# A change to a kernel

A Trainium2 kernel in raw Bass. Each change is traced through the code before it is run; then its result is given, and at the end why.

## The inputs

From the reference program:

~~~python
kernel_name = 'mk_perceiver_d2_seqx_r2_0c2e60'
~~~

The reference program's inputs, by name, type and shape:

~~~text
x: float32 [4, 128, 512]
ctx_1024: float32 [4, 2048, 512]
L0_xattn_Wq: float32 [512, 512]
L0_xattn_bq: float32 [512]
L0_xattn_Wk: float32 [512, 512]
L0_xattn_bk: float32 [512]
L0_xattn_Wv: float32 [512, 512]
L0_xattn_bv: float32 [512]
L0_xattn_Wo: float32 [512, 512]
L0_xattn_bo: float32 [512]
L0_attn_W_in: float32 [2320, 512]
L0_attn_conv_w: float32 [1280, 4]
L0_attn_conv_b: float32 [1280]
L0_attn_dt_bias: float32 [16]
L0_attn_A_log: float32 [16]
L0_attn_D_param: float32 [16]
L0_attn_norm_w: float32 [1024]
L0_attn_W_out: float32 [512, 1024]
L0_ffn_gate_w: float32 [8, 512]
L0_ffn_gate_b: float32 [8]
L0_ffn_expert_bias: float32 [8]
L0_ffn_w1: float32 [8, 512, 2048]
L0_ffn_b1: float32 [8, 2048]
L0_ffn_w2: float32 [8, 2048, 512]
L0_ffn_b2: float32 [8, 512]
L1_xattn_w_q: float32 [512, 512]
L1_xattn_b_q: float32 [512]
L1_xattn_w_kv: float32 [512, 1024]
L1_xattn_b_kv: float32 [1024]
L1_xattn_w_out: float32 [512, 512]
L1_xattn_b_out: float32 [512]
L1_attn_Wq: float32 [512, 512]
L1_attn_bq: float32 [512]
L1_attn_Wk: float32 [512, 512]
L1_attn_bk: float32 [512]
L1_attn_Wv: float32 [512, 512]
L1_attn_bv: float32 [512]
L1_attn_Wo: float32 [512, 512]
L1_attn_bo: float32 [512]
L1_ffn_gate_w: float32 [8, 512]
L1_ffn_w_gate: float32 [8, 256, 512]
L1_ffn_w_up: float32 [8, 256, 512]
L1_ffn_w_down: float32 [8, 512, 256]
~~~

## The kernel

This version passes the check below. Parts that the changes do not touch are left out, as marked.

~~~python
from contextlib import ExitStack
import math
import concourse.bass as bass
from concourse import mybir
F32 = mybir.dt.float32
ALU = mybir.AluOpType
ACT = mybir.ActivationFunctionType
AX = mybir.AxisListType
P = 128
B = 4
T = B * P
D = 512
# ... lines 13 to 20 left out
DI = 1024
NS = 128
HD = 64
CB = (DI + 2 * NS) // P
TAPS = 4
# ... lines 26 to 34 left out
EPS = 1e-5
COL = {}
_n = 0
for _name, _w in (("bq0", 4), ("bk0", 4), ("bq1", 4), ("bk1", 4), ("bv1x", 4), ("bq2", 4), ("bk2", 4),
                  ("conv_w", CB * TAPS), ("conv_b", CB),
# ... lines 40 to 45 left out
for _name, _w in (("bo0", D), ("bv1", D), ("bo1", D), ("bv2", D), ("bo2", D),
                  ("norm_w", DI), ("d_param", DI), ("dt_bias", H), ("a_log", H),
# ... lines 48 to 72 left out
    def wait_read(self, eng, key):
        eng.wait_ge(self.read[self.reader[key]], self.count[key])
    def signal(self, key):
        return self.read[self.reader[key]]
def build(nc, a, out):
    ctx = ExitStack()
    with ctx:
        def sb(name, shape):
            return ctx.enter_context(nc.sbuf_tensor(name, shape, F32))
        def sem(name):
            return ctx.enter_context(nc.semaphore(name))
# ... lines 84 to 88 left out
        X = sb("X", [P, B, D])
# ... lines 90 to 95 left out
        stats = sb("stats", [P, B, 6])
        mv = sb("mv", [P, B, 2])
        small = sb("small", [P, 8, B])
# ... lines 99 to 153 left out
        w_zdt = part(0, KD, DI + H)
        w_xbc = part(9, KD, CB * P)
        w_out = part(19, DI // P, D)
        wo0 = part(27, KD, D)
        pre = part(27, CB, B * (P + TAPS - 1))
        conv = part(38, CB, T)
        zsil = part(48, B, DI)
        sig = part(56, 4, D)
        dtx = part(0, B, DI)
        xD = part(9, B, DI)
# ... lines 164 to 166 left out
        gated = part(48, B, DI)
        gT = part(38, DI // P, T)
        xtok = part(60, B, DI)
        sqj = part(36, DI)
# ... lines 171 to 186 left out
        vt = part(33, B, D)
        v2 = part(33, B, 2 * D)
        sc = part(41, 4, 4 * P)
        pr = part(56, 4, 4 * P)
        prT = part(60, 4, 4 * P)
        o1 = part(64, B, D)
        wg = [part(at, KD, I1) for at in (17, 48)]
        wu = [part(at, KD, I1) for at in (19, 50)]
        wd = [part(at, IB, D) for at in (21, 52)]
        sgF = part(25, IB, P)
        huF = part(26, IB, P)
        ps = ctx.enter_context(nc.psum_tensor("ps", [P, 8, 512], F32))
        def col(name, i=0):
            return cols[:, COL[name][0] + i:COL[name][0] + i + 1]
        def row(name):
            return rows[:, ROW[name][0]:ROW[name][1]]
        consts_made = sem("consts_made")
        consts_loaded = sem("consts_loaded")
        x_loaded = sem("x_loaded")
# ... lines 206 to 213 stand in the diff
        s3 = [sem("s3_ready"), sem("s3_act"), sem("s3_dve")]
        ctx_loaded = [sem(f"ctx_loaded{j}") for j in range(NZB)]
        ctx_split = sem("ctx_split")
        ctx_summed = sem("ctx_summed")
        w_loaded = sem("w_loaded")
        w_split = sem("w_split")
        masks_made = sem("masks_made")
        pool_step = sem("pool_step")
        q_ready = sem("q_ready")
        q_hi_made = sem("q_hi_made")
        q_rest_made = sem("q_rest_made")
        w_hi_made = sem("w_hi_made")
        ctx_hi_made = sem("ctx_hi_made")
        kv_tile = sem("kv_tile")
        kv_hi = sem("kv_hi")
        kv_read = sem("kv_read")
        scores_ready = sem("scores_ready")
        max_part = sem("max_part")
        max_ready = sem("max_ready")
# ... lines 233 to 242 left out
        conv_sig = sem("conv_sig")
        conv_acc = sem("conv_acc")
        conv_ready = sem("conv_ready")
        pad_zero = sem("pad_zero")
        dt_step_act = sem("dt_step_act")
        dt_in = sem("dt_in")
# ... lines 249 to 251 left out
        sq_ready = sem("sq_ready")
# ... lines 253 to 293 left out
        plan2 += [(("xbc", m), "act") for m in range(CB)]
# ... lines 295 to 307 left out
        tiles2 = Tiles(s2, plan2)
# ... lines 309 to 339 left out
        def _(sp):
# ... lines 341 to 343 left out
            sp.dma_start(X[:], a["x"].rearrange("b p d -> p b d")).then_inc(x_loaded, 16)
# ... lines 345 to 400 left out
            sp.dma_start(out.rearrange("b p d -> p b d"), X[:]).then_inc(stored, 16)
            sp.wait_ge(stored, 16)
        @block.gpsimd
        def _(pool):
# ... lines 405 to 440 left out
            def batch_splits(b, last):
                for g in range(G):
# ... lines 443 to 447 left out
                    elif not last or g < G - 1:
# ... lines 449 to 453 left out
                batch_splits(b, False)
            batch_splits(B - 1, True)
            pool.wait_ge(o_written, B * G + 2)
            near_diagonal(upper[:], 1.0, ALU.is_ge, 0.0, [[1, P]], -1, masks_made, 1)
            near_diagonal(later[:], 1.0, ALU.is_gt, 0.0, [[-1, P]], 1, masks_made, 3)
            near_diagonal(causal[:], 0.0, ALU.is_gt, -MASK, [[0, 4], [-1, P]], 1, masks_made, 5)
            pool.memset(ones[:], 1.0).then_inc(masks_made, 1)
            pool.iota(count[:], [[1, P]], base=0, channel_multiplier=0, allow_small_or_imprecise_dtypes=True)\
                .then_inc(masks_made, 1)
            pool.iota(own[:], [[0, 8]], base=0, channel_multiplier=1, allow_small_or_imprecise_dtypes=True)\
                .then_inc(masks_made, 1)
            pool.wait_ge(tiles2.ready, tiles2.number[("o0", B - 1)] + 1)
            pool.memset(pre.rearrange("p m (b t) -> p m b t", b=B)[:, :, :, 0:TAPS - 1], 0.0)\
                .then_inc(pad_zero, 1)
        @block.scalar
        def _(act):
            steps = [0]
            def step(ins):
# ... lines 472 to 481 stand in the diff
            def turn_read_one(tiles, st, dst, b):
                tiles.wait_ready(act, (st, "turn", b))
# ... lines 484 to 490 stand in the diff
            turn_read(tiles1, "n0", xnT0)
            act.wait_ge(consts_loaded, 32)
            def k_rounded(tile, g, j):
                act.wait_ge(kv_tile, tile + 1)
                act.activation(KT_hi[g % 2][:, j * ZB:(j + 1) * ZB], ps[:, 7], ACT.Identity, bias=col("bk0", g))\
                   .then_inc(kv_hi, 1)
            def exps(s, i):
                act.wait_ge(max_ready, s + 1)
                act.wait_ge(turned, 4 * s + 4)
                for c in range(2):
                    act.activation(probs[:, c * 1024:(c + 1) * 1024],
                                   ps[:, 2 * c:2 * c + 2].rearrange("p a z -> p (a z)"), ACT.Exp,
                                   bias=negmax[:, i % 2, 0:1], accum_out=rsum[:, (i // 4) % 2, i % 4, c:c + 1])\
                       .then_inc(probs_ready, 1)
            def probs_read(s, q):
                act.wait_ge(turned, 4 * s + (q + 1 + 4))
                act.activation(probsT[:, q], ps[:, 4].rearrange("p (c q) -> p c q", c=4), ACT.Copy)\
                   .then_inc(probsT_read["act"], 1)
# ... lines 509 to 516 left out
                if project:
                    k_rounded(tile, (i // 4 + 1) % G, i % 4)
                if more_context and 10 <= i <= 13:
                    context_rounded(b + 1, 2 * (i - 10) + 1)
                if before:
                    probs_read(s - 1, 2)
                if scores:
                    exps(s, i)
                if more_context and 9 <= i <= 12:
                    context_rounded(b + 1, 2 * (i - 9))
            for n in range(2 * NZB):
                context_rounded(0, n)
            for j in range(NZB):
                k_rounded(3 * j, 0, j)
            head(0, 0, PROLOGUE, before=False, more_context=False)
            with act.Fori(0, B - 1) as b:
                for i in range(1, H + 1):
                    head(b * H + i, i, b * 2 * H + (PROLOGUE + tiles_before(i)), b)
            for i in range(1, H + 1):
# ... lines 536 to 549 stand in the diff
            act.activation(dts[:, 4], dts[:, 3], ACT.Ln).then_inc(dt_step_act, 1)
            act.activation(rinv[:, 0], row("a_log"), ACT.Exp).then_inc(dt_step_act, 1)
            for n, (b, f) in enumerate([(b, f) for b in range(B) for f in range(2)]):
# ... lines 553 to 566 stand in the diff
                    act.activation(xtok[:, b, f * 512:(f + 1) * 512], ps[:, tiles2.bank(("xt", b, f))],
                                   ACT.Copy).then_inc(tiles2.read["act"], 1)
            for n, (b, q) in enumerate(SEG):
                tiles2.wait_ready(act, ("seg", b, q))
                if n >= 4:
                    tiles2.wait_ready(act, ("y", b - 1, 1))
                act.activation(decay[:, n % 4], ps[:, tiles2.bank(("seg", b, q))], ACT.Exp)\
                   .then_inc(tiles2.read["act"], 1)
            for b in range(B):
# ... lines 576 to 591 stand in the diff
            def tile_tokens(l, t):
                act.wait_ge(gathered[l], t + 1)
                act.activation(xg, ps[:, 3].rearrange("p (k s) -> p k s", k=KD), ACT.Copy).then_inc(xg_ready[l], 1)
            tile_tokens(0, 0)
            with act.Fori(0, TILES) as t:
                for q in range(4):
                    act.wait_ge(h_quarter, t * 4 + q + 1)
                    act.wait_ge(quarter_done, t * 4 + q + 3)
                    for m in range(4):
                        ins = act.activation(hT[q % 2][:, m], ps[:, q % 2, m * P:(m + 1) * P], ACT.Relu,
                                             bias=w1q[q][:, KD * FQ + m:KD * FQ + m + 1])
# ... lines 603 to 609 stand in the diff
                    act.activation(kT[:, m], ps[:, tiles3.bank(("k" + st, m))], ACT.Identity,
                                   bias=col(kbias, m)).then_inc(tiles3.read["act"], 1)
                if st == "3":
                    tiles3.wait_ready(act, "row0")
                    for m in range(G):
                        ins = act.activation(row0v[:, m], ps[:, tiles3.bank("row0"), m * B:(m + 1) * B],
                                             ACT.Identity, bias=col("bv1x", m), scale=1.0 / Z)
                    ins.then_inc(tiles3.read["act"], 1)
                base = 0 if st == "3" else B * G
                for scored, turned_, _ in attention_steps():
                    for b, r in scored:
                        n = b * 4 + r
                        act.wait_ge(sm_scaled, base + n + 1)
                        if n >= 4:
                            tiles3.wait_ready(act, ("t" + st, b - 1, r))
                            if st == "4":
                                act.wait_ge(sm_probs, n - 3)
                        if st == "3":
                            if r == 0 and b >= 2:
                                tiles3.wait_read(act, ("pv3", b - 2, 0))
                            for g in range(G):
                                h = 4 * g + r
                                ins = act.activation(pr[:, n % 4, g * P:(g + 1) * P], sc[:, n % 4, g * P:(g + 1) * P],
                                                     ACT.Exp, bias=row_max[:, 1, n % 4, g:g + 1],
                                                     accum_out=sums[:, b % 2, 0, h:h + 1])
                            ins.then_inc(sm_exp, 1)
                        else:
                            bank = tiles3.bank(("s4", b, r))
                            for g in range(G):
                                ins = act.activation(pr[:, n % 4, g * P:(g + 1) * P], ps[:, bank, g * P:(g + 1) * P],
                                                     ACT.Exp, bias=row_max[:, 1, n % 4, g:g + 1])
                            ins.then_inc(tiles3.read["act"], 1)
                    for b, r in turned_:
                        tiles3.wait_ready(act, ("t" + st, b, r))
                        if b >= 1:
                            tiles3.wait_ready(act, ("pv" + st, b - 1, 0 if st == "3" else 1))
                        act.activation(prT[:, r], ps[:, tiles3.bank(("t" + st, b, r))], ACT.Copy)\
                           .then_inc(tiles3.read["act"], 1)
                for b in range(B):
                    turn_read_one(tiles3, "a" + st, xnT, b)
                    if st == "3":
                        tiles3.wait_read(act, ("a3", "turn", b))
                        act.activation(xnT[:, :, b * P:b * P + 1], row0v[:, :, b:b + 1], ACT.Copy)\
                           .then_inc(row0_written, 1)
# ... lines 654 to 660 stand in the diff
            def gate(t):
                act.wait_ge(gu_tile, t * 2 + 1)
                act.wait_ge(hu_ready, t + 1)
                act.activation(sgF, ps[:, 0, 0:IB * P].rearrange("p (m s) -> p m s", m=IB), ACT.Sigmoid)\
                   .then_inc(g_sig, 1)
                tile_tokens(1, t + 1)
            tile_tokens(1, 0)
            with act.Fori(0, TILES // 2) as i:
                for n in range(2):
                    gate(i * 2 + n)
            gate(TILES - 1)
        @block.vector
        def _(dve):
            steps = [0]
            def step(ins):
                steps[0] += 1
                ins.then_inc(dve_step, 1)
                dve.wait_ge(dve_step, steps[0])
            def last_step(ins):
                steps[0] += 1
                ins.then_inc(dve_step, 1)
            def newton(v, r, t):
                step(dve.tensor_tensor(t, v, r, ALU.mult))
# ... lines 684 to 699 stand in the diff
            def add_output(tiles, st, bias=None):
                if bias is not None:
                    for b in range(B):
                        ins = dve.tensor_tensor(X[:, b], X[:, b], row(bias), ALU.add)
                    step(ins)
                for b in range(B):
# ... lines 706 to 712 stand in the diff
            for n in range(2):
                dve.wait_ge(w_hi_made, n + 1)
                dve.tensor_tensor(w_lo[:, n], w_raw[:, n], w_hi[:, n].bitcast(F32), ALU.subtract).then_inc(w_split, 1)
            dve.wait_ge(consts_loaded, 32)
            for m in range(G):
                tiles1.wait_ready(dve, ("q0", m))
                dve.tensor_scalar(xn[:, :, m * P:(m + 1) * P],
                                  ps[:, tiles1.bank(("q0", m))].rearrange("p (b t) -> p b t", b=B), col("bq0", m), QSCALE,
                                  ALU.add, ALU.mult).then_inc(tiles1.read["dve"], 1)
            tiles1.wait_read(dve, ("q0", G - 1))
            def k_rest(k, g, j):
                dve.wait_ge(kv_hi, k + 1)
                o = slice(j * ZB, (j + 1) * ZB)
                dve.scalar_tensor_tensor(KT_lo[g % 2][:, o], ps[:, 7], col("bk0", g), KT_hi[g % 2][:, o].bitcast(F32),
                                         ALU.add, ALU.subtract).then_inc(kv_read, 1)
            def v_read(tile, v, pair):
                dve.wait_ge(kv_tile, tile + 1)
                dve.tensor_tensor(V[pair][:, 2 * v:2 * v + 2], ps[:, 7].rearrange("p (c d) -> p c d", c=2),
                                  bv0[:, pair * 2 * P:(pair + 1) * 2 * P].unsqueeze(1).to_broadcast([P, 2, 2 * P]),
                                  ALU.add).then_inc(kv_read, 1)
            def context_sum(batch, n):
# ... lines 734 to 737 left out
                dve.tensor_reduce(dst, ctx_raw[:, j, k], AX.X, ALU.add).then_inc(ctx_summed, 1)
# ... lines 739 to 750 left out
            def group_output(n, g, batch):
# ... lines 752 to 755 left out
                own(dve.tensor_tensor(osum[:, 0], rsum[:, g % 2, :, 0], rsum[:, g % 2, :, 1], ALU.add), 1)
                own(dve.tensor_scalar(osum[:, 1], osum[:, 0], 1e-10, None, ALU.add), 2)
# ... lines 758 to 775 left out
                    context_sum(b + 1, 2 * (i - 9))
                if values:
                    for k, v in enumerate(value_tiles(i)[0]):
                        v_read(tile + (1 + k), v, value_tiles(i)[1])
                if before and i % 4 == 0:
                    group_output(b * G + (i // 4 - 1), i // 4 - 1, b)
            for n in range(2 * NZB):
                context_sum(0, n)
            for j in range(NZB):
                k_rest(j, 0, j)
                v_read(3 * j + 1, 2 * j, 0)
                v_read(3 * j + 2, 2 * j + 1, 0)
            head(0, 0, PROLOGUE, before=False, more_context=False)
            with dve.Fori(0, B - 1) as b:
                for i in range(1, H + 1):
                    head(b * H + i, i, b * 2 * H + (PROLOGUE + tiles_before(i)), b)
            for i in range(1, H + 1):
                head((B - 1) * H + i, i, (B - 1) * 2 * H + PROLOGUE + tiles_before(i), B - 1, scores=i < H,
                     project=i < H - G, values=i < 8, more_context=False)
# ... lines 795 to 801 stand in the diff
                                  row("dt_bias"), ALU.add).then_inc(tiles2.read["dve"], 1)
            tiles2.wait_read(dve, ("dt", B - 1))
            step(dve.tensor_scalar(dts[:, 8], dts[:, 0], -1.0, None, ALU.mult))
            dve.tensor_tensor(dts[:, 1], dts[:, 0], dts[:, 8], ALU.max).then_inc(dt_in, 1)
            dve.wait_ge(dt_step_act, 1)
            dve.tensor_scalar(dts[:, 3], dts[:, 2], 1.0, None, ALU.add).then_inc(dt_in, 1)
            dve.wait_ge(dt_in, 2)
            step(dve.tensor_scalar(dts[:, 5], dts[:, 3], -1.0, None, ALU.add))
            step(dve.tensor_scalar(dts[:, 6], dts[:, 5], 0.0, None, ALU.is_equal))
            dve.wait_ge(dt_step_act, 3)
            step(dve.tensor_tensor(dts[:, 5], dts[:, 5], dts[:, 6], ALU.add))
            step(dve.tensor_tensor(dts[:, 7], dts[:, 4], dts[:, 6], ALU.add))
            step(dve.reciprocal(dts[:, 6], dts[:, 5]))
            step(dve.tensor_tensor(dts[:, 7], dts[:, 7], dts[:, 2], ALU.mult))
            step(dve.tensor_tensor(dts[:, 7], dts[:, 7], dts[:, 6], ALU.mult))
            step(dve.scalar_tensor_tensor(dts[:, 8], dts[:, 0], 0.0, dts[:, 7], ALU.max, ALU.add))
            for b in range(B):
                ins = dve.scalar_tensor_tensor(dts[:, 9, b * H:(b + 1) * H], dts[:, 8, b * H:(b + 1) * H], -1.0,
                                               rinv[:, 0], ALU.mult, ALU.mult)
            step(ins)
            for n, (b, f) in enumerate([(b, f) for b in range(B) for f in range(2)]):
# ... lines 823 to 844 stand in the diff
                                  xtok[:, b].rearrange("p (h d) -> p h d", h=H),
                                  dts[:, 8, b * H:(b + 1) * H].unsqueeze(2).to_broadcast([P, H, HD]),
                                  ALU.mult).then_inc(dtx_ready, 1)
                last_step(dve.tensor_tensor(xD[:, b], xtok[:, b], row("d_param"), ALU.mult))
            for b in range(B):
                tiles2.wait_ready(dve, ("gt", b))
                dve.tensor_tensor(GT[:, b], ps[:, tiles2.bank(("gt", b)), 0:P], upper[:], ALU.mult)\
                   .then_inc(tiles2.read["dve"], 1)
            tiles2.wait_read(dve, ("gt", B - 1))
            dve.wait_ge(dve_step, steps[0])
            def segments(n):
                b, q = SEG[n]
                if n >= 4:
                    tiles2.wait_ready(dve, ("seg",) + SEG[n - 4])
                o = b * H + q * 4
                dve.tensor_tensor(seg[:, n % 4].rearrange("p (h j) -> p h j", h=4),
                                  later[:].unsqueeze(1).to_broadcast([P, 4, P]),
                                  dts[:, 9, o:o + 4].unsqueeze(2).to_broadcast([P, 4, P]),
                                  ALU.mult).then_inc(seg_ready, 1)
            def weights(n):
                b, q = SEG[n]
                tiles2.wait_read(dve, ("seg", b, q))
                d4 = decay[:, n % 4].rearrange("p (h i) -> p h i", h=4)
                dve.tensor_tensor(d4, d4, GT[:, b].unsqueeze(1).to_broadcast([P, 4, P]), ALU.mult)\
                   .then_inc(mat_ready, 1)
            for n in range(4):
                segments(n)
            for b in range(B):
                for q in range(4):
                    weights(b * 4 + q)
                    if b < B - 1:
                        segments((b + 1) * 4 + q)
                for f in range(2):
                    o = slice(f * 512, (f + 1) * 512)
                    tiles2.wait_ready(dve, ("y", b, f))
                    ins = dve.tensor_tensor(xD[:, b, o], ps[:, tiles2.bank(("y", b, f))], xD[:, b, o], ALU.add)
                    ins.then_inc(tiles2.read["dve"], 1)
# ... lines 882 to 895 stand in the diff
                    o = slice(b * E, (b + 1) * E)
                    src = ps[:, tiles.bank((st, b)), 0:E]
                    if bias:
                        ins = dve.tensor_tensor(gat[:, 0, o], src, row("gate_b"), ALU.add)
                    else:
                        ins = dve.tensor_copy(gat[:, 0, o], src)
                    ins.then_inc(tiles.read["dve"], 1)
                tiles.wait_read(dve, (st, B - 1))
                if bias:
                    for b in range(B):
                        o = slice(b * E, (b + 1) * E)
                        ins = dve.tensor_tensor(gat[:, 0, o], gat[:, 0, o], row("expert_b"), ALU.add)
                    step(ins)
                def view(i):
                    return gat[:, i].rearrange("p (b e) -> p b e", b=B)
                step(dve.tensor_reduce(topv[:, 0], view(0), AX.X, ALU.max))
                step(dve.tensor_tensor(view(2), view(0), topv[:, 0].unsqueeze(2).to_broadcast([P, B, E]),
                                       ALU.is_equal))
                step(dve.tensor_tensor(view(3), view(2), ramp8[:].unsqueeze(1).to_broadcast([P, B, E]), ALU.mult))
                step(dve.tensor_reduce(topv[:, 2], view(3), AX.X, ALU.max))
# ... lines 916 to 918 left out
            def route_tokens(tiles, l):
# ... lines 920 to 929 left out
                for m in range(2, MORE + 1):
                    step(dve.scalar_tensor_tensor(extra, tokens, float(m * P), extra, ALU.is_gt, ALU.add))
                step(dve.tensor_copy(route[:, 2, E:2 * E], extra))
                for at, d in ((2, 1), (3, 2), (2, 4)):
                    step(dve.tensor_tensor(route[:, 5 - at, E:2 * E], route[:, at, E:2 * E],
                                           route[:, at, E - d:2 * E - d], ALU.add))
# ... lines 936 to 939 left out
                step(dve.tensor_reduce(expert[:, 0:MORE], v, AX.X, ALU.add))
# ... lines 941 to 943 left out
                step(dve.scalar_tensor_tensor(jump, jump, -1.0, ramp8[:], ALU.add, ALU.add))
# ... lines 945 to 947 left out
                dve.scalar_tensor_tensor(rank[:, 1], rank[:, 0], float(P), R, ALU.mult, ALU.add)\
# ... lines 949 to 951 left out
                step(dve.tensor_reduce(slot[:], rank[:, 0], AX.X, ALU.add))
                step(dve.tensor_scalar(slot[:], slot[:], E * P - 1.0, None, ALU.add))
# ... lines 954 to 969 left out
            def next_pick(l, t):
                dve.wait_ge(gathered[l], t + 1)
                dve.wait_ge(pick_ready[l], t + 1)
                dve.tensor_scalar(slot[:], slot[:], -float(P), None, ALU.add).then_inc(tile_step[l], 1)
                dve.wait_ge(tile_step[l], t * 2 + 1)
                pick_tile(l)
            def tile_output(l, t):
                dve.wait_ge(combined[l], t + 1)
                dve.tensor_copy(y_tile, ps[:, 2]).then_inc(y_written[l], 1)
                dve.wait_ge(combined[l], t + 2)
                dve.wait_ge(put_ready[l], t + 1)
                dve.tensor_scalar(own[:, 0:1], own[:, 0:1], float(P), None, ALU.add).then_inc(tile_step[l], 1)
                dve.wait_ge(tile_step[l], t * 2 + 2)
                put_tile(l)
            first_tile(tiles2, 0)
            with dve.Fori(0, TILES) as t:
                next_pick(0, t)
                dve.wait_ge(quarter_done, t * 4 + 8)
                tile_output(0, t)
            for b in range(B):
# ... lines 990 to 996 stand in the diff
                                      1.0 if st == "3" else QSCALE, ALU.add, ALU.mult)\
                       .then_inc(tiles3.read["dve"], 1)
                S4 = lambda v: v.rearrange("p (h z) -> p h z", h=4)
                def heads(v):
                    return v.rearrange("p (h d) -> p h d", h=H)
                def halves(b, n):
                    return v2[:, b].rearrange("p (h n d) -> p h n d", h=H, n=2)[:, :, n]
                for b in range(B):
                    tiles3.wait_ready(dve, ("v" + st, b))
                    dst = heads(vt[:, b]) if st == "3" else halves(b, 0)
                    dve.tensor_tensor(dst, heads(ps[:, tiles3.bank(("v" + st, b))]), heads(row(vbias)), ALU.add)\
                       .then_inc(tiles3.read["dve"], 1)
                if st == "4":
                    tiles3.wait_read(dve, ("v4", B - 1))
                    for b in range(B):
                        ins = dve.tensor_copy(halves(b, 1), halves(b, 0))
                    step(ins)
                    for b in range(B):
# ... lines 1015 to 1021 left out
                def score_maxima(b, r):
# ... lines 1023 to 1027 left out
                    if st == "3":
                        dve.tensor_tensor(S4(sc[:, n % 4]), src, causal[:], ALU.add).then_inc(tiles3.read["dve"], 1)
                        src = S4(sc[:, n % 4])
                        tiles3.wait_read(dve, ("s3", b, r))
                    step(dve.tensor_reduce(row_max[:, 0, n % 4], src, AX.X, ALU.max))
                    dve.tensor_scalar(row_max[:, 1, n % 4], row_max[:, 0, n % 4], -1.0, None, ALU.mult)\
                       .then_inc(sm_scaled, 1)
                def score_sums(b, r):
# ... lines 1036 to 1038 left out
                    step(dve.tensor_reduce(some, S4(pr[:, n % 4])[:, :, 1:P], AX.X, ALU.add))
                    dve.tensor_tensor(all_, some, S4(pr[:, n % 4])[:, :, 0], ALU.add).then_inc(sm_probs, 1)
                def outputs(b):
# ... lines 1042 to 1059 left out
                        tiles3.wait_ready(dve, ("pv4", b, f))
                        src = ps[:, tiles3.bank(("pv4", b, f))].rearrange("p (h n d) -> p h n d", h=8, n=2)
                        for n, dst, factor in ((0, o1, 2), (1, xn, 3)):
                            ins = dve.tensor_tensor(dst[:, b, o].rearrange("p (h d) -> p h d", h=8), src[:, :, n],
                                                    rinv[:, factor, hs].unsqueeze(2).to_broadcast([P, 8, DK]), ALU.mult)
                        ins.then_inc(tiles3.read["dve"], 1)
                    tiles3.wait_read(dve, ("pv4", b, 1))
                    dve.tensor_tensor(xn[:, b], xn[:, b], o1[:, b], ALU.add).then_inc(attn_ready, 1)
                for n in range(LAST):
                    if n < 4 * B:
                        score_maxima(n // 4, n % 4)
                    if st == "4" and 1 <= n <= 4 * B:
                        score_sums((n - 1) // 4, (n - 1) % 4)
                    for b in range(B):
                        if n == 4 * b + 4 + LAG:
                            outputs(b)
                add_output(tiles3, "o" + st, obias)
            step(dve.tensor_reduce(csum[:].rearrange("p k b -> p b k"),
                                   csum_blk[:].rearrange("p (b n) k -> p b k n", b=B), AX.X, ALU.add))
# ... lines 1079 to 1085 stand in the diff
            step(dve.tensor_scalar(own[:, 0:1], own[:, 0:1], -float(TILES * P), None, ALU.add))
            route_tokens(tiles3, 1)
            def small_expert(t):
                next_pick(1, t)
                dve.wait_ge(g_sig, t + 1)
                dve.wait_ge(down_done, t + 2)
                dve.tensor_tensor(huF, ps[:, 0, 0:IB * P].rearrange("p (m s) -> p m s", m=IB), sgF, ALU.mult)\
                   .then_inc(hu_step, 1)
                dve.wait_ge(hu_step, t + 1)
                dve.wait_ge(gu_tile, t * 2 + 2)
                dve.tensor_tensor(huF, huF, ps[:, 1, 0:IB * P].rearrange("p (m s) -> p m s", m=IB), ALU.mult)\
                   .then_inc(hu_ready, 1)
                dve.wait_ge(down_done, t + 3)
                tile_output(1, t)
            first_tile(tiles3, 1)
            with dve.Fori(0, TILES // 2) as i:
                for n in range(2):
                    small_expert(i * 2 + n)
            small_expert(TILES - 1)
            for b in range(B):
                dve.tensor_copy(X[:, b], ps[:, 4 + b]).then_inc(y_added, 1)
        @block.tensor
        def _(pe):
# ... lines 1109 to 1245 left out
            for m in range(CB):
                by_channel(tiles2, ("xbc", m), w_xbc, m, xnT)
            for b in range(B):
                by_token(tiles2, ("dt", b), xnT, b, w_zdt, DI, DI + H)
# ... lines 1250 to 1252 left out
            for b in range(B):
                for f in range(2):
                    key = ("xt", b, f)
                    pe.wait_ge(conv_ready, 4 * f + 4)
                    tiles2.wait_free(pe, key)
                    for c in range(4):
                        ins = pe.transpose(ps[:, tiles2.bank(key), c * P:(c + 1) * P],
                                           conv[:, 4 * f + c, b * P:(b + 1) * P], ident[:])
                    ins.then_inc(tiles2.ready, 1)
            pe.wait_ge(conv_ready, CB)
            for b in range(B):
                tiles2.wait_free(pe, ("gt", b))
                pe.matmul(ps[:, tiles2.bank(("gt", b)), 0:P], conv[:, CB - 2, b * P:(b + 1) * P],
                          conv[:, CB - 1, b * P:(b + 1) * P], start=True, stop=True).then_inc(tiles2.ready, 1)
# ... lines 1267 to 1294 left out
            for b in range(B):
                tiles2.wait_read(pe, ("gturn", b, 1))
                by_token(tiles2, ("mo", b), gT, b, w_out, 0, D, chunks=DI // P)
# ... lines 1298 to 1358 left out
            for b in range(B):
                pe.matmul(ps[:, 4 + b], ident[:], X[:, b], start=True, stop=False)
# ... lines 1361 to 1371 left out
            def small_attention(st, norm, wq, wk, wv, wo, kvT):
                turn(tiles3, "n" + st, xn, lambda b: pe.wait_ge(xn_ready[norm], b + 1))
# ... lines 1374 to 1446 left out
            for b in range(B):
                pe.matmul(ps[:, 4 + b], ident[:], X[:, b], start=True, stop=True)
# ... lines 1449 to 1475 left out
def kernel(**inputs):
# ... lines 1477 to 1484 left out
    d_xbc, d_dt = DI, DI + CB * P
    arrays = {
# ... lines 1487 to 1494 left out
        "w_zdt": _chunks(np.concatenate([w_in[:, :DI], w_in[:, d_dt:]], axis=1)),
# ... lines 1496 to 1508 left out
    conv_w = v["L0_attn_conv_w"].reshape(CB, P, TAPS).transpose(1, 0, 2).reshape(P, CB * TAPS)
    gates = [v[n].T.reshape(KD, P, E).transpose(1, 0, 2).reshape(P, KD * E) for n in ("L0_ffn_gate_w", "L1_ffn_gate_w")]
    arrays["cols"] = np.concatenate([
        _cols(v["L0_xattn_bq"]), _cols(v["L0_xattn_bk"]), _cols(v["L1_xattn_b_q"]), _cols(kvb[:D]), _cols(kvb[D:]),
        _cols(v["L1_attn_bq"]), _cols(v["L1_attn_bk"]), conv_w, _cols(v["L0_attn_conv_b"]),
# ... lines 1514 to 1527 left out
~~~

## The check

Each version is built for the chip and then run in the instruction-level simulator with its race detector on. The run must end, and the outputs must be finite and agree with the reference within bounds. A version can fail by a data race, a semaphore race, a deadlock, NaN or inf, wrong values, a read of memory that it has not written, or a refusal by the build. The simulator fills memory that was never written with NaN and refuses most reads of bytes that still belong to an earlier tile.

## Change 1, to the kernel above

~~~diff
--- before.py
+++ after.py
@@ -206,8 +206,6 @@
         w0_loaded = sem("w0_loaded")
         act_step = sem("act_step")
         dve_step = sem("dve_step")
-        var_ready = [sem(f"var_ready{n}") for n in range(6)]
-        rstd_guess = [sem(f"rstd_guess{n}") for n in range(6)]
         xn_ready = [sem(f"xn_ready{n}") for n in range(6)]
         s1 = [sem("s1_ready"), sem("s1_act"), sem("s1_dve")]
         s2 = [sem("s2_ready"), sem("s2_act"), sem("s2_dve")]
@@ -472,10 +470,6 @@
                 steps[0] += 1
                 ins.then_inc(act_step, 1)
                 act.wait_ge(act_step, steps[0])
-            def rstd_start(n):
-                act.wait_ge(var_ready[n], 1)
-                step(act.activation(small[:, 1], small[:, 0], ACT.Ln))
-                act.activation(small[:, 1], small[:, 1], ACT.Exp, scale=-0.5).then_inc(rstd_guess[n], 1)
             def turn_read(tiles, st, dst):
                 for b in range(B):
                     turn_read_one(tiles, st, dst, b)
@@ -484,7 +478,6 @@
                 act.activation(dst[:, :, b * P:(b + 1) * P],
                                ps[:, tiles.bank((st, "turn", b))].rearrange("p (k t) -> p k t", k=KD),
                                ACT.Copy).then_inc(tiles.read["act"], 1)
-            rstd_start(0)
             act.wait_ge(w_loaded, 16)
             for n in range(2):
                 act.activation(w_hi[:, n], w_raw[:, n], ACT.Copy).then_inc(w_hi_made, 1)
@@ -536,14 +529,22 @@
                 head((B - 1) * H + i, i, (B - 1) * 2 * H + PROLOGUE + tiles_before(i), scores=i < H, project=i < H - G,
                      more_context=False)
             turn_read(tiles2, "a0", xnT)
-            rstd_start(1)
             turn_read(tiles2, "n1", xnT)
             act.wait_ge(pad_zero, 1)
             preb = pre.rearrange("p m (b t) -> p m b t", b=B)
+            def conv_sigmoid(m):
+                act.wait_ge(conv_acc, m + 1)
+                if m >= 4:
+                    act.wait_ge(conv_ready, m - 3)
+                act.activation(sig[:, m % 4], conv[:, m], ACT.Sigmoid).then_inc(conv_sig, 1)
             for m in range(CB):
                 tiles2.wait_ready(act, ("xbc", m))
                 act.activation(preb[:, m, :, TAPS - 1:], ps[:, tiles2.bank(("xbc", m))].rearrange("p (b t) -> p b t", b=B),
                                ACT.Copy).then_inc(tiles2.read["act"], 1)
+                if m >= 2:
+                    conv_sigmoid(m - 2)
+            conv_sigmoid(CB - 2)
+            conv_sigmoid(CB - 1)
             act.wait_ge(dt_in, 1)
             act.activation(dts[:, 2], dts[:, 1], ACT.Exp, scale=-1.0).then_inc(dt_step_act, 1)
             act.wait_ge(dt_in, 2)
@@ -553,14 +554,9 @@
                 tiles2.wait_ready(act, ("z", b, f))
                 if n >= 4:
                     tiles2.wait_read(act, ("z", (n - 4) // 2, (n - 4) % 2))
+                else:
+                    act.wait_ge(conv_ready, CB)
                 act.activation(sig[:, n % 4], ps[:, tiles2.bank(("z", b, f))], ACT.Sigmoid).then_inc(z_sig, 1)
-            for m in range(CB):
-                act.wait_ge(conv_acc, m + 1)
-                if m >= 4:
-                    act.wait_ge(conv_ready, m - 3)
-                elif m == 0:
-                    tiles2.wait_read(act, ("z", B - 1, 1))
-                act.activation(sig[:, m % 4], conv[:, m], ACT.Sigmoid).then_inc(conv_sig, 1)
             for b in range(B):
                 for f in range(2):
                     tiles2.wait_ready(act, ("xt", b, f))
@@ -576,16 +572,12 @@
                 act.wait_ge(gated_ready, b + 1)
                 step(act.activation(sqj, gated[:, b], ACT.Square, accum_out=small[:, 4, b:b + 1]))
             act.sem_inc(sq_ready, 1)
-            act.wait_ge(dt_in, 3)
-            step(act.activation(small[:, 6], small[:, 5], ACT.Ln))
-            act.activation(small[:, 6], small[:, 6], ACT.Exp, scale=-0.5).then_inc(sq_ready, 1)
             for b in range(B):
                 for f in range(2):
                     tiles2.wait_ready(act, ("gturn", b, f))
                     act.activation(gT[:, 4 * f:4 * f + 4, b * P:(b + 1) * P],
                                    ps[:, tiles2.bank(("gturn", b, f))].rearrange("p (k t) -> p k t", k=4),
                                    ACT.Copy).then_inc(tiles2.read["act"], 1)
-            rstd_start(2)
             turn_read(tiles2, "n2", xnT)
             tiles2.wait_ready(act, "oneT")
             act.activation(onehotT, ps[0:E, tiles2.bank("oneT")], ACT.Copy).then_inc(tiles2.read["act"], 1)
@@ -603,7 +595,6 @@
                     ins.then_inc(h_written, 1)
                 tile_tokens(0, t + 1)
             def small_attention(st, norm, kbias, wait_w):
-                rstd_start(norm)
                 turn_read(tiles3, "n" + st, xnT)
                 for m in range(G):
                     tiles3.wait_ready(act, ("k" + st, m))
@@ -654,7 +645,6 @@
             row0v = small[:, 4:8]
             small_attention("3", 3, "bk1", 9)
             small_attention("4", 4, "bk2", 9)
-            rstd_start(5)
             turn_read(tiles3, "n5", xnT)
             act.wait_ge(choice_ready, 1)
             act.activation(topv[:, 1], topv[:, 0], ACT.Sigmoid).then_inc(choice_ready, 1)
@@ -684,16 +674,19 @@
                 step(dve.tensor_tensor(t, t, r, ALU.mult))
                 step(dve.tensor_scalar(t, t, -0.5, 1.5, ALU.mult, ALU.add))
                 step(dve.tensor_tensor(r, r, t, ALU.mult))
-            def layernorm(n):
-                for b in range(B):
-                    ins = dve.bn_stats(stats[:, b], X[:, b])
-                step(ins)
+            def rsqrt(v, r, t):
+                step(dve.tensor_scalar(r, v, 1.0, -0.5, ALU.mult, ALU.add))
+                newton(v, r, t)
+            def layernorm(n, with_stats=True):
+                if with_stats:
+                    for b in range(B):
+                        ins = dve.bn_stats(stats[:, b], X[:, b])
+                    step(ins)
                 for b in range(B):
                     ins = dve.bn_aggr(mv[:, b], stats[:, b])
                 step(ins)
-                dve.tensor_scalar(small[:, 0], mv[:, :, 1], EPS, None, ALU.add).then_inc(var_ready[n], 1)
-                dve.wait_ge(rstd_guess[n], 1)
-                newton(small[:, 0], small[:, 1], small[:, 2])
+                step(dve.tensor_scalar(small[:, 0], mv[:, :, 1], EPS, None, ALU.add))
+                rsqrt(small[:, 0], small[:, 1], small[:, 2])
                 for b in range(B):
                     dve.tensor_scalar(xn[:, b], X[:, b], mv[:, b, 0:1], small[:, 1, b:b + 1],
                                       ALU.subtract, ALU.mult).then_inc(xn_ready[n], 1)
@@ -706,7 +699,11 @@
                     tiles.wait_ready(dve, (st, b))
                     ins = dve.tensor_tensor(X[:, b], ps[:, tiles.bank((st, b))], X[:, b], ALU.add)
                     ins.then_inc(tiles.read["dve"], 1)
+                    if b >= 1:
+                        tiles.wait_read(dve, (st, b - 1))
+                        dve.bn_stats(stats[:, b - 1], X[:, b - 1])
                 tiles.wait_read(dve, (st, B - 1))
+                step(dve.bn_stats(stats[:, B - 1], X[:, B - 1]))
             dve.wait_ge(consts_made, 8)
             dve.wait_ge(x_loaded, 16)
             layernorm(0)
@@ -795,7 +792,25 @@
             dve.wait_ge(rows_loaded, 16)
             dve.wait_ge(masks_made, 9)
             add_output(tiles2, "o0", "bo0")
-            layernorm(1)
+            layernorm(1, with_stats=False)
+            preb = pre.rearrange("p m (b t) -> p m b t", b=B)
+            def silu(m):
+                dve.wait_ge(conv_sig, m + 1)
+                dve.tensor_tensor(conv[:, m], conv[:, m], sig[:, m % 4], ALU.mult).then_inc(conv_ready, 1)
+            for m in range(CB):
+                cm = conv[:, m].rearrange("p (b t) -> p b t", b=B)
+                tiles2.wait_read(dve, ("xbc", m))
+                step(dve.tensor_scalar(cm, preb[:, m, :, 0:P], col("conv_w", m * TAPS), col("conv_b", m),
+                                       ALU.mult, ALU.add))
+                for k in range(1, TAPS):
+                    ins = dve.scalar_tensor_tensor(cm, preb[:, m, :, k:k + P], col("conv_w", m * TAPS + k), cm,
+                                                   ALU.mult, ALU.add)
+                    if k < TAPS - 1:
+                        step(ins)
+                ins.then_inc(conv_acc, 1)
+                if m >= 1:
+                    silu(m - 1)
+            silu(CB - 1)
             for b in range(B):
                 tiles2.wait_ready(dve, ("dt", b))
                 dve.tensor_tensor(dts[:, 0, b * H:(b + 1) * H], ps[:, tiles2.bank(("dt", b)), 0:H],
@@ -823,22 +838,6 @@
                 dve.wait_ge(z_sig, n + 1)
                 dve.tensor_tensor(zsil[:, b, f * 512:(f + 1) * 512], ps[:, tiles2.bank(("z", b, f))],
                                   sig[:, n % 4], ALU.mult).then_inc(tiles2.read["dve"], 1)
-            preb = pre.rearrange("p m (b t) -> p m b t", b=B)
-            def silu(m):
-                dve.wait_ge(conv_sig, m + 1)
-                dve.tensor_tensor(conv[:, m], conv[:, m], sig[:, m % 4], ALU.mult).then_inc(conv_ready, 1)
-            for m in range(CB):
-                cm = conv[:, m].rearrange("p (b t) -> p b t", b=B)
-                if m == 0:
-                    tiles2.wait_read(dve, ("xbc", CB - 1))
-                step(dve.tensor_scalar(cm, preb[:, m, :, 0:P], col("conv_w", m * TAPS), None, ALU.mult))
-                for k in range(1, TAPS):
-                    step(dve.scalar_tensor_tensor(cm, preb[:, m, :, k:k + P], col("conv_w", m * TAPS + k), cm,
-                                                  ALU.mult, ALU.add))
-                dve.tensor_scalar(cm, cm, col("conv_b", m), None, ALU.add).then_inc(conv_acc, 1)
-                if m >= 1:
-                    silu(m - 1)
-            silu(CB - 1)
             for b in range(B):
                 tiles2.wait_read(dve, ("xt", b, 1))
                 dve.tensor_tensor(dtx[:, b].rearrange("p (h d) -> p h d", h=H),
@@ -882,14 +881,13 @@
                 tiles2.wait_read(dve, ("y", b, 1))
                 dve.tensor_tensor(gated[:, b], xD[:, b], zsil[:, b], ALU.mult).then_inc(gated_ready, 1)
             dve.wait_ge(sq_ready, 1)
-            dve.tensor_scalar(small[:, 5], small[:, 4], 1.0 / DI, EPS, ALU.mult, ALU.add).then_inc(dt_in, 1)
-            dve.wait_ge(sq_ready, 2)
-            newton(small[:, 5], small[:, 6], small[:, 7])
+            step(dve.tensor_scalar(small[:, 5], small[:, 4], 1.0 / DI, EPS, ALU.mult, ALU.add))
+            rsqrt(small[:, 5], small[:, 6], small[:, 7])
             for b in range(B):
                 dve.scalar_tensor_tensor(gated[:, b], gated[:, b], small[:, 6, b:b + 1], row("norm_w"),
                                          ALU.mult, ALU.mult).then_inc(gated_ready, 1)
             add_output(tiles2, "mo")
-            layernorm(2)
+            layernorm(2, with_stats=False)
             def gating(tiles, st, bias):
                 for b in range(B):
                     tiles.wait_ready(dve, (st, b))
@@ -990,7 +988,7 @@
                 dve.tensor_copy(X[:, b], ps[:, 4 + b]).then_inc(y_added, 1)
             dve.wait_ge(y_added, B)
             def small_attention(st, norm, qbias, vbias, obias):
-                layernorm(norm)
+                layernorm(norm, with_stats=(st == "3"))
                 for m in range(G):
                     tiles3.wait_ready(dve, ("q" + st, m))
                     dve.tensor_scalar(qT[:, m], ps[:, tiles3.bank(("q" + st, m))], col(qbias, m),
@@ -1079,7 +1077,7 @@
             dve.sem_inc(csum_ready, 1)
             small_attention("3", 3, "bq1", "bv1", "bo1")
             small_attention("4", 4, "bq2", "bv2", "bo2")
-            layernorm(5)
+            layernorm(5, with_stats=False)
             gating(tiles3, "gate1", False)
             dve.sem_inc(choice_ready, 1)
             dve.wait_ge(choice_ready, 2)
~~~

### Trace

1. The hunks, in order.
 - Semaphores `var_ready` and `rstd_guess` are deleted.
 - ACT loses `rstd_start` (Ln and Exp on `small[:, 0:2]`) and all its calls.
 - ACT's conv sigmoids move into the xbc loop, before the dt work. They touch `sig`, `conv`, `conv_acc`, `conv_ready`, `conv_sig`.
 - ACT's z sigmoids gain `conv_ready >= CB` for n < 4.
 - ACT loses the Ln/Exp on `small[:, 5:7]`, with `dt_in >= 3` and the second `sq_ready`.
 - DVE gains `rsqrt(v, r, t)`, and `layernorm` gains `with_stats`.
 - `add_output` computes `bn_stats` per batch.
 - DVE's conv moves before dt, the bias is fused into the first tap, and the last tap carries `conv_acc`.
 - The gated norm uses `rsqrt`. Norms 1, 2, 4 and 5 skip the statistics loop.

2. Deleted semaphores: does a visible user remain? Every printed `var_ready` and `rstd_guess` line is removed. For `dt_in`, the remaining increments are the `ALU.max` line and the `+ 1.0` line, total 2, and the remaining waits are 1 and 2. For `sq_ready`, `act.sem_inc(sq_ready, 1)` meets `dve.wait_ge(sq_ready, 1)`. The counts agree.

3. Conv pipeline: can ACT and DVE wait on each other? CB = (1024+256)/128 = 10.
 - Trip m=0: ACT reads xbc 0 with no sigmoid. DVE's `wait_read(("xbc", 0))` passes, conv 0 ends and `conv_acc` is 1.
 - m=1: ACT reads xbc 1. DVE makes conv 1, then `silu(0)` wants `conv_sig >= 1`.
 - m=2: ACT reads xbc 2 and runs `conv_sigmoid(0)`, whose `conv_acc >= 1` holds. `silu(0)` then proceeds.
 - m=6: `conv_sigmoid(4)` wants `conv_acc >= 5` and `conv_ready >= 1`. Conv 4 follows `silu(2)`, which needs sigmoid 2, issued on ACT's trip 4. Both are already behind.
 - End: sigmoids 8 and 9 follow the loop, with `conv_acc` at 9 and 10. `silu(9)` brings `conv_ready` to 10.
 No cycle appears between them. PE issues xbc before dt, and the xbc banks are freed by ACT reads that precede each sigmoid. dt tiles wait for DVE, which reaches them after `silu(CB - 1)`, needing only ACT's conv work. ACT's later `dt_in >= 1` follows that. The z bank plan is in left-out lines.

4. `sig` reuse: could a z sigmoid overwrite a slot `silu` still reads? Conv sigmoid 4 writes slot 0 after `conv_ready >= 1`, meaning `silu(0)` is done. For 9, slot 1 waits for `conv_ready >= 6`, so `silu(5)` is done. z n=0..3 waits for `conv_ready >= 10`. z n=4..7 waits for the read of z n-4. Each slot is guarded.

5. Conv addresses: does the earlier write hit live bytes? `conv` is CB*T = 5120 floats and begins at page 38. `pre` begins at 27 with 10*4*131 = 5240 floats. With 512-float pages, which the spacing of `xnT`-sized weights suggests, `pre` ends at 37.24, `conv` spans 38 to 48, and `zsil` starts at 48. `w_out` ends at 27. `sig` is 56 to 60. The printed neighbours are disjoint. The attention buffers there are left out, but DVE starts conv only after the o0 projection and norm 1. `part`'s definition is also left out.

6. Conv data: `conv[:, m]` taps 0 to 2 are stepped. Tap 3 increments `conv_acc`, ACT reads after it, and `silu` reads after `conv_sig`, so the dropped step is covered through ACT. `pre`'s zeros are ordered by ACT's `act.wait_ge(pad_zero, 1)` before the first read increment, which DVE then waits for. The fused `col("conv_w")`, `col("conv_b")` scalars are two [P, 1] fp32 operands; the Trainium skill's Vector engine page requires only that two such scalars share a dtype.

7. `add_output` statistics: is `X[:, b-1]` complete? `tiles.wait_read(dve, (st, b - 1))` waits on the increment attached to that add. The last batch waits for `(st, B - 1)` before its `bn_stats`. Are stats 0 to 2 complete before `bn_aggr`? The final `step` waits for the last `bn_stats`; DVE's queue is described as strict FIFO and a following op does not start until the pipe empties, so the earlier three, with whole instructions between, are behind it. Norms 1, 2, 4, 5 directly follow outputs o0, mo, o3, o4. Norm 3 follows the copy from `ps` into `X` and keeps the loop. No stale statistics.

8. `rsqrt`: what does its first line compute? `dve.tensor_scalar(r, v, 1.0, -0.5, ALU.mult, ALU.add)` gives r0 = v*1.0 + (-0.5) = v - 0.5. The operation is an add, so no inverse square root is formed. Previously r0 was exp(-0.5*ln v), already close to v^-0.5. `newton` then runs one pass with no loop: t = v*r, t = t*r, t = 1.5 - 0.5t, r = r*t. Can that single pass rescue the guess?
 - v = 1: r0 = 0.5, v*r0² = 0.25, factor 1.375, r = 0.6875. The true value is 1, so the error is 31%.
 - v = 0.1: r0 = -0.4, factor 1.492, r = -0.597. The true value is 3.162, so even the sign is wrong.
 - v = 2: r0 = 1.5, factor 1.5 - 2.25 = -0.75, r = -1.125. The true value is 0.707.
 Only a narrow range near v = 1.36 lands close. A tangent at 1 would be 1.5 - 0.5v, which this is not.

9. Does the error reach the output? `layernorm` multiplies `X - mean` by `small[:, 1]`, and `xn` feeds the queries, the Mamba input, the router and both attentions. The gated norm multiplies by `small[:, 6]`. Nothing renormalises either by a per-token scale. With unit-like variance the first queries shrink by about a third, and the mixer's output scale, or its sign for small mean squares, is wrong. Routing picks may change as well.

10. Could it become inf or NaN instead? The Newton result grows about as -0.5*v^4 for large v. It is finite for moderate variances, no Ln or square root of a negative remains on this path, and the softmax exponents subtract the maximum. The input distribution is not printed, so an overflow through successive blocks remains a lesser possibility.

11. Ranking: the orderings in steps 3 to 7 close on their waits. The guess v - 0.5 is wrong on every schedule and at all six layer norms plus the gated norm. The forecast is a run that ends with finite but wrong outputs.

Verdict before the run: it gives wrong values (chance of passing: 3 in 100).

### Result

The version produced NaN or inf.

~~~text
NonfiniteError: stats has 2 nonfinite elements, 0.26041666666666663%
~~~

## Trying a fix

Step 8 finds the fault, and step 10 its overflow. The message's 2 elements at 0.26% make a view of P times 6, so one batch's `stats` went nonfinite. The repair must supply v to the power -0.5 inside `rsqrt`, which serves every norm.

~~~diff
--- before.py
+++ after.py
@@ -676,5 +676,5 @@
                 step(dve.tensor_tensor(r, r, t, ALU.mult))
             def rsqrt(v, r, t):
-                step(dve.tensor_scalar(r, v, 1.0, -0.5, ALU.mult, ALU.add))
+                step(dve.tensor_scalar(r, v, 1.0, -0.5, ALU.mult, ALU.pow))
                 newton(v, r, t)
             def layernorm(n, with_stats=True):
~~~

The first scalar leaves v unchanged and the second becomes its exponent, so `newton` refines a good guess at all six layer norms and the gated norm. v is positive through EPS. Semaphores, step counts and memory stay as they were. The risks are that the build does not take a power operation here, and a buffer or bank fault in left-out lines that the overflow hid; both weigh less than the evident fit of -0.5 as an exponent. Chance of passing: 88 in 100.

The patched version was refused by the build.

~~~text
DOES NOT COMPILE: (TensorScalarPtr: I-1882)Source Kernel "kernel:"File "kernel.py",line 678 [INTERNAL_ERROR] [NCC_IXCG864] ISA check failed
 6# 0x00005577DB78659B in bin/walrus_driver
[cut]
~~~

### A second try, on top of the first

The run shows nothing against the first cause, but its patch fell short. The build refuses a `TensorScalarPtr` at line 678 of `kernel.py` with "ISA check failed"; the trace is cut after that. The first patch altered only the first line of `rsqrt`, whose second operation became `ALU.pow`, so this form of the power operation is likely what the build refuses. Nothing ran, so later faults stay unseen. The repair can form v^-0.5 from operations that the kernel already uses on DVE. One `newton` pass needs a near guess. Averaging s and v/s, from s = (v + 1)/2, stays positive and converges to the square root for every positive v; its reciprocal is the guess. Here each dependent operation gets its own `step`. The place remains `rsqrt`, which all seven norms share.

~~~diff
--- before.py
+++ after.py
@@ -676,5 +676,10 @@
                 step(dve.tensor_tensor(r, r, t, ALU.mult))
             def rsqrt(v, r, t):
-                step(dve.tensor_scalar(r, v, 1.0, -0.5, ALU.mult, ALU.pow))
+                step(dve.tensor_scalar(r, v, 0.5, 0.5, ALU.mult, ALU.add))
+                for _ in range(12):
+                    step(dve.reciprocal(t, r))
+                    step(dve.scalar_tensor_tensor(t, v, 0.5, t, ALU.mult, ALU.mult))
+                    step(dve.scalar_tensor_tensor(r, r, 0.5, t, ALU.mult, ALU.add))
+                step(dve.reciprocal(r, r))
                 newton(v, r, t)
             def layernorm(n, with_stats=True):
~~~

Far from the root each round about halves the guess, near it the error is squared. Twelve rounds cover v from EPS = 1e-5 to about 1e5. Every value stays positive and finite, and only `small` slots already passed are written. `dve_step` rises by 37 per call, matched by the same `steps` counter. A left-out fault of the moved convolution, or a left-out wait on `dve_step`, could still show; both look unlikely. Chance of passing: 87 in 100.

The patched version passed the check.

The pass confirms that the guess in `rsqrt` was the fault, and the patch cures it; no chip run was made. It does not confirm where the overflow began, nor the stated range of v. It gives up the single-instruction guess: each call now has 38 waited DVE operations before `newton`. The change's other parts stay, and all seven norms use `rsqrt`, so no other place needs mending. No hunk was tested alone.

## Why change 1 failed

The rule is arithmetic in the code: `newton` only polishes a guess that is already near v^-0.5. After `rsqrt` as the change wrote it, a row with large v leaves the norm with rms of about 0.5·v^4.5 instead of 1. Before the change, `ACT.Ln` and then `ACT.Exp` with `scale=-0.5` supplied a near guess. A chip computes the same expression in fp32, so its outputs would be wrong too; not run.

The trace in hindsight. Step 8 found the faulty line and its sample values recount correctly. Step 10 gives the growth as v^4 rightly, but it ranks overflow as the lesser possibility on the strength of "finite for moderate variances", without following that growth through the blocks. Step 11's forecast of finite outputs rests on that and was false. Step 5's 37.24 should be 37.23, which changes nothing. Its "The printed neighbours are disjoint" overlooks `wo0`, which begins at 27 like `pre`. The overlap is harmless: the memset of `pre` waits until the last `o0` product is ready, and ACT waits for `pad_zero` before it writes `pre`.

The code gave no ground for assuming moderate variances. `gated` is a product of `xD` and `zsil`, both grown from a mis-scaled `xn`, and the gated norm applies the v^4.5 growth to it. The result, projected through `w_out`, is added to `X`, whose variance `bn_stats` then takes. That is a candidate route only, since the message names no norm. Step 9 itself noted that nothing renormalises, which argues for runaway growth rather than for merely wrong values. The inputs are not printed, so the overflow point could not be computed.

Step 7 leaned too far on the pipe emptying: the Trainium skill's Vector engine page says the drain does not make a same-engine read-after-write safe. Its order still closes, as `stats` 2 has a later `bn_stats` and `step` before `bn_aggr`; the patched version keeps those lines. The trace named no second fault, and the pass of the patched version shows none.

To carry over. When a change replaces the starting guess of a Newton reciprocal square root, evaluate guess and step at small and large v, and carry the growth power through later products to the next squaring before choosing between wrong values and overflow.
